# A change to a kernel

A Trainium2 kernel in raw Bass. Each change is traced through the code before it is run; then its result is given, and at the end why.

## The inputs

From the reference program:

~~~python
kernel_name = 'mk_gnn_preln_d1_gnn_r32_f8d3ec'
~~~

The reference program's inputs, by name, type and shape:

~~~text
x: float32 [50000, 128]
src: int32 [25000]
dst: int32 [25000]
L0_gnn_W1_0: float32 [256, 128]
L0_gnn_b1_0: float32 [128]
L0_gnn_W2_0: float32 [128, 128]
L0_gnn_b2_0: float32 [128]
L0_gnn_ln_g0: float32 [128]
L0_gnn_ln_b0: float32 [128]
L0_gnn_W1_1: float32 [256, 128]
L0_gnn_b1_1: float32 [128]
L0_gnn_W2_1: float32 [128, 128]
L0_gnn_b2_1: float32 [128]
L0_gnn_ln_g1: float32 [128]
L0_gnn_ln_b1: float32 [128]
~~~

## The kernel

This version passes the check below. Parts that the changes do not touch are left out, as marked.

~~~python
from contextlib import ExitStack
import concourse.bass as bass
from concourse import mybir
F32 = mybir.dt.float32
BF16 = mybir.dt.bfloat16
I32 = mybir.dt.int32
ALU = mybir.AluOpType
ACT = mybir.ActivationFunctionType
AX = mybir.AxisListType
P = 128
EPS = 1e-5
SLOPE = 0.01
HALO = 8
WIDE = P + 2 * HALO
K = 4
RX = 4
RM = 3
RB = 3
RW = 6
RO = 3
RC = 3
RH = 4
RP = 3
W = 112
PARTS = 3
def build(nc, x, src, dst, weights, out):
    N, D = x.shape
    E = src.shape[0]
    NODE_TILES = -(-N // P)
    ROW = 2 * P
    PAIRS = -(-E // ROW)
    EDGE_TILES = 2 * PAIRS
    NPAD = -(-N // (4 * P)) * 4 * P
    SUM_TILES = NPAD // P + 1
    GROUPS = EDGE_TILES // K
    assert EDGE_TILES % K == 0
    COLS = K * P
    SLOTS = GROUPS * COLS
    SPAN = HALO + ROW + HALO
    NODE_GROUPS = NPAD // COLS
    assert NODE_GROUPS == 2 * GROUPS
    LINE = 16
    LINES = NODE_TILES // LINE + 1
    STARTS = LINES * LINE
    PB, CB = P.bit_length() - 1, LINE.bit_length() - 1
    AHEAD = 448
    LAST = N - P
    h_dram = [nc.dram_tensor(f"h{l}_rows", [NPAD, D], F32, kind="Internal").ap() for l in range(2)]
    sums_dram = nc.dram_tensor("sums_rows", [SUM_TILES * P, D], F32, kind="Internal").ap()
    dst_dram = nc.dram_tensor("dst_lines", [EDGE_TILES, WIDE], F32, kind="Internal").ap()
    count_dram = nc.dram_tensor("counts", [EDGE_TILES, PARTS, P], BF16, kind="Internal").ap()
    b_dram = nc.dram_tensor("b_rows", [SLOTS + P, D + 1], F32, kind="Internal").ap()
    part_dram = nc.dram_tensor("dst_parts", [2, EDGE_TILES, WIDE], BF16, kind="Internal").ap()
    starts_dram = nc.dram_tensor("starts", [STARTS], I32, kind="Internal").ap()
    with ExitStack() as ctx:
        def sb(name, shape, dt=F32):
            return ctx.enter_context(nc.sbuf_tensor(name, shape, dt))
        def sem(name):
            return ctx.enter_context(nc.semaphore(name))
        def per_layer(name):
            return [sem(f"{name}{l}") for l in range(2)]
        e_h1T = sb("e_h1T", [P, GROUPS, COLS])
        h1_flat = e_h1T[:, :, :].rearrange("p g c -> p (g c)")
        def over(g, shape):
            size = 1
            for n in shape[1:]:
                size *= n
            view = h1_flat[0:shape[0], g * COLS:g * COLS + size]
            names = "abc"[0:len(shape) - 1]
            sizes = {name: n for name, n in zip(names, shape[1:])}
            return view.rearrange(f"p ({' '.join(names)}) -> p {' '.join(names)}", **sizes)
        ident = sb("ident", [P, P])
# ... lines 73 to 97 left out
        LINE_OUT = 16 * (3 + PARTS)
# ... lines 99 to 136 left out
        psum = [ctx.enter_context(nc.psum_tensor(f"psum{i}", [P, K, P], F32)) for i in range(8)]
# ... lines 138 to 152 left out
        MASKS = 9
        CONSTS = 11
        COLS_MADE = 2
# ... lines 156 to 189 left out
        NODE_V = [5, 7, 8]
        EDGE_V, EDGE_T = 13, 6
# ... lines 192 to 197 left out
        RT = 4
# ... lines 199 to 204 left out
        e_yT = sb("e_yT", [P, COLS])
        e_zs = sb("e_zs", [P, COLS])
        e_v = sb("e_v", [P, 2, COLS])
        e_yn = sb("e_yn", [P, K, D])
        e_rows = sb("e_rows", [P, RP, K, D + 1])
        w_win = sb("w_win", [P, RW, K, D + 1])
        w_rel = sb("w_rel", [P, RW, K])
        w_oh = sb("w_oh", [P, RH, K, P])
        w_out = sb("w_out", [P, RO, K, D])
        x_ring = [e_x[:, c, 0, :, :] for c in range(RX)] + [w_out[:, c, :, :] for c in range(RO)] + [e_zs[:, :].rearrange("p (k d) -> p k d", k=K)]
        RQ = RX + RO + 1
        n_stats = sb("n_stats", [P, 12, 6])
# ... lines 217 to 226 left out
        n_shift = sb("n_shift", [P, 12])
# ... lines 228 to 230 left out
        rows_out = [sem(f"rows_out_{k}") for k in range(RP)]
        win_in = [sem(f"win_in_{k}") for k in range(RW)]
# ... lines 233 to 239 left out
        z_summed, z_sloped, z_made, hid_made = per_layer("z_summed"), sem("z_sloped"), sem("z_made"), per_layer("hid_made")
        m_summed, m_made, same_made = sem("m_summed"), sem("m_made"), per_layer("same_made")
        y_summed, yT_copied = per_layer("y_summed"), per_layer("yT_copied")
        y_turned, y_normed = sem("y_turned"), sem("y_normed")
# ... lines 244 to 247 left out
        nodes_sloped, nodes_raised = sem("nodes_sloped"), sem("nodes_raised")
        rel_made, oh_made = per_layer("rel_made"), per_layer("oh_made")
        placed, nodes_made = per_layer("placed"), sem("nodes_made")
        hi_turned, hi_copied = sem("hi_turned"), sem("hi_copied")
        b_h, b_z, b_m, b_e, b_f, b_p = psum[0], psum[1], psum[2], psum[5], psum[6], psum[7]
        b_y = (psum[3], psum[4])
        def flat(bank):
            return bank[:, :, :].rearrange("p a b -> p (a b)")
        b_line = [flat(b)[:, 0:2 * WIDE] for b in (psum[1], psum[2])]
        def wait_apart(eng, semaphore, value):
            eng.wait_ge(semaphore, value)
            eng.sem_inc(waited, 1)
        def sp_general(sp):
            def node_step(k, base, n):
                table = x if k == 0 else sums_dram
                sp.dma_start(g_rows[:, 0, :], table[bass.ds(base, P), :]).then_inc(node_in[k], 16)
                if k == 2:
                    sp.dma_start(g_x[:, :], x[bass.ds(base, P), :]).then_inc(node_in[k], 16)
                wait_apart(sp, node_vector[k], NODE_V[k] * n + NODE_V[k])
                target = (h_dram[0], h_dram[1], out)[k]
                sp.dma_start(target[bass.ds(base, P), :], g_node[:, 4, :]).then_inc(node_out[k], 16)
                wait_apart(sp, node_out[k], 16 * n + 16)
            sp.wait_ge(weights_made, 1)
# ... lines 271 to 280 left out
        def pool_general(pool):
# ... lines 282 to 285 left out
            for l in range(2):
                pool.wait_ge(node_out[l], 16 * NODE_TILES)
                pool.wait_ge(sums_zeroed, 16 * (l + 1))
                with pool.Fori(0, EDGE_TILES) as t:
                    wait_apart(pool, edge_vector[l], EDGE_V * t + 7)
                    for c, table in enumerate((h_dram[l][0:N, :], h_dram[l][0:N, :], sums_dram)):
                        pool.indirect_dma_start(g_rows[:, c, :], None, table,
                                                bass.IndirectOffsetOnAxis(g_idx[:, c:c + 1], 0)).then_inc(edge_in[l], 16)
                    wait_apart(pool, edge_vector[l], EDGE_V * t + EDGE_V)
                    pool.indirect_dma_start(sums_dram, bass.IndirectOffsetOnAxis(g_idx[:, 2:3], 0),
                                            g_msg[:, 1, :], None).then_inc(edge_out[l], 16)
                    wait_apart(pool, edge_out[l], 16 * t + 16)
        def scalar_general(act):
            act.wait_ge(weights_made, 1)
            for k in range(3):
                with act.Fori(0, NODE_TILES) as n:
                    act.wait_ge(node_vector[k], NODE_V[k] * n + 2)
                    nc.scalar.activation(g_root[:, 0:1], g_mean[:, 1:2], ACT.Sqrt,
                                         bias=eps_col[:, 0:1]).then_inc(node_root[k], 1)
        def vector_general(dve):
            dve.wait_ge(blanks_made, 4)
            def node_steps(k, n, steps):
                def step(ins):
                    steps[0] += 1
                    ins.then_inc(node_vector[k], 1)
                    wait_apart(dve, node_vector[k], NODE_V[k] * n + steps[0])
# ... lines 312 to 331 left out
                def step(ins):
                    count[0] += 1
                    ins.then_inc(edge_vector[l], 1)
                    wait_apart(dve, edge_vector[l], EDGE_V * t + count[0])
# ... lines 336 to 367 left out
        def tensor_general(pe):
            for l in range(2):
                with pe.Fori(0, EDGE_TILES) as t:
                    def after(dve_steps):
                        pe.wait_ge(edge_vector[l], EDGE_V * t + dve_steps)
                    after(1)
                    nc.tensor.transpose(psum[0][:, 0, :], g_key[:, :], ident[:, :]).then_inc(edge_tensor[l], 1)
                    pe.wait_ge(edge_in[l], 48 * t + 48)
                    for c in range(2):
# ... lines 377 to 380 left out
                    nc.tensor.matmul(psum[2][:, 0, :], g_hT[:, 1, :], w1[l][:, 1, :], start=False,
                                     stop=True).then_inc(edge_tensor[l], 1)
                    after(10)
                    nc.tensor.transpose(psum[3][:, 0, :], g_hid[:, 1, :], ident[:, :]).then_inc(edge_tensor[l], 1)
                    after(11)
                    nc.tensor.matmul(psum[4][:, 0, :], g_hidT[:, :], w2[l][:, :], start=True,
                                     stop=True).then_inc(edge_tensor[l], 1)
                    after(12)
                    nc.tensor.matmul(psum[5][:, 0, :], g_same[:, 0, :], g_msg[:, 0, :], start=True,
                                     stop=True).then_inc(edge_tensor[l], 1)
        R0, R1 = 6, 4
        LINE_AHEAD = 0
        STEPS = (GROUPS + R0 + 4, GROUPS + R1 + 5)
        def active(g):
            return 0 <= g < GROUPS
        def uses(g, ring):
            return g // ring + 1
        def in_layer(l, g, ring, total):
            return uses(g, ring) + (len(range(g % ring, total, ring)) if l == 1 else 0)
        def need(eng, semaphore, count):
            if count > 0:
                eng.wait_ge(semaphore, count)
        def load_nodes(eng, to, w, signal):
            first = w * COLS
            if first + COLS <= N:
                eng.dma_start(to[:, :, :], x[first:first + COLS, :].rearrange("(j p) d -> p j d", p=P)).then_inc(signal, 16)
            else:
                whole = (N - first) // P
                for j in range(whole):
                    eng.dma_start(to[:, j, :], x[first + j * P:first + (j + 1) * P, :]).then_inc(signal, 16)
                eng.dma_start(to[0:N % P, whole, :], x[N - N % P:N, :]).then_inc(signal, 16)
        def loads_of(w):
            first = w * COLS
            return 16 if first + COLS <= N else 16 * ((N - first) // P + 1)
        def store_nodes(eng, l, w):
            first = w * COLS
            signal, rows = (stored[0][w % RO], w_out[:, w % RO, :, :]) if l == 0 else (stored[1][w % RQ], x_ring[w % RQ])
            if l == 0 or first + COLS <= N:
                eng.dma_start((h_dram[1], out)[l][first:first + COLS, :].rearrange("(j p) d -> p j d", p=P), rows).then_inc(signal, 16)
            else:
                whole = (N - first) // P
                eng.dma_start(out[first:first + whole * P, :].rearrange("(j p) d -> p j d", p=P), rows[:, 0:whole, :]).then_inc(signal, 16)
                eng.dma_start(out[N - N % P:N, :], rows[0:N % P, whole, :]).then_inc(signal, 16)
        def all_stored(l, slot):
            ring = (RO, RQ)[l]
            return 16 * len(range(slot, NODE_GROUPS, ring)) + (16 if l == 1 and slot == (NODE_GROUPS - 1) % ring else 0)
        def line_parts(b):
            return e_line[0:2, b % RB, :, :].rearrange("p k c -> p (k c)").bitcast(BF16)[:, 0:K * WIDE]
        def windows(u):
            return range(2 * u, 2 * u + 2) if active(u) else ()
        def store_rows(eng, l, r):
            eng.wait_ge(rows_made[l], r + 1)
            eng.dma_start(b_dram[r * COLS:(r + 1) * COLS, :].rearrange("(k p) d -> p k d", p=P),
                          e_rows[:, r % RP, :, :]).then_inc(rows_out[r % RP], 16)
        def sp_fast(sp):
            starts = [sp.alloc_register(f"start_{j}") for j in range(K)]
            def load_line(l, b):
                need(sp, same_made[0] if l == 0 else line_spread, b - RB + 1)
                if l == 1 and b < RB:
                    sp.wait_ge(same_made[0], GROUPS)
                if l == 0:
                    sp.dma_start(e_line[:, b % RB, :, :].rearrange("p k c -> p (k c)"),
                                 dst_dram[b * K:(b + 1) * K, :].rearrange("k c -> (k c)").partition_broadcast(P)).then_inc(line_in[b % RB], 16)
                else:
                    sp.dma_start(line_parts(b), part_dram[:, b * K:(b + 1) * K, :].rearrange("h k c -> h (k c)")).then_inc(line_in[b % RB], 16)
            def load_count(l, q):
                if q >= RC:
                    if l == 0:
                        sp.wait_ge(y_summed[0], max(q - RC, 1))
                    else:
                        sp.wait_ge(m_finished, q - RC + 1)
                elif l == 1:
                    sp.wait_ge(y_summed[0], GROUPS)
                tiles = count_dram[q * K:(q + 1) * K, :, :]
                if l == 0:
                    sp.dma_start(e_count[0:PARTS, q % RC, :].rearrange("c (k i) -> c k i", k=K), tiles.rearrange("k c i -> c k i")).then_inc(count_in[q % RC], 16)
                else:
                    sp.dma_start(e_count[:, q % RC, 0:P], tiles.rearrange("k c i -> (k c) i")).then_inc(count_in[q % RC], 16)
            def load_windows(l, u):
                last = min(u + 1, GROUPS - 1)
                for q in range(max(last - RP + 1, 0), last + 1):
                    sp.wait_ge(rows_out[q % RP], 16 * in_layer(l, q, RP, GROUPS))
                for w in windows(u):
                    need(sp, placed[l], w - RW + 1)
                    if l == 1 and w < RW:
                        sp.wait_ge(placed[0], NODE_GROUPS)
                    sp.load(starts, start_row[0:1, w * K:(w + 1) * K])
                    for j in range(K):
                        at = sp.snap(starts[j], min_val=0, max_val=E)
                        sp.dma_start(w_win[0:W, w % RW, j, :], b_dram[bass.ds(at, W), :]).then_inc(win_in[w % RW], 16)
            sp.wait_ge(parts_cast, 1)
            for h in range(2):
                halves = part_dram[h, :, :].rearrange("(p a) c -> p a c", a=2)
                for a in range(2):
                    sp.dma_start(halves[:, a, :], part_rows[h][:, a * P:a * P + WIDE]).then_inc(parts_out, 16)
            for s in range(-2, STEPS[0] + 1):
                if s == 4:
                    sp.wait_ge(consts_made, 1)
                    for k in range(K):
                        sp.dma_start(b2_block[k * PARTS:(k + 1) * PARTS, k, :], bias_rows[:, 1, :]).then_inc(block_out, 16)
                    sp.dma_start(w_win[W:W + 1, :, :, 0:D].rearrange("p w k d -> p (w k) d"), const_rows[0:1, 0, :].unsqueeze(1).to_broadcast([1, RW * K, D])).then_inc(const_out, 16)
                if active(s + LINE_AHEAD):
                    load_line(0, s + LINE_AHEAD)
                if active(s - 1):
                    load_count(0, s - 1)
                for w in windows(s - R0 - 5):
                    sp.wait_ge(nodes_made, w + 1)
                    store_nodes(sp, 0, w)
                if active(s - R0 - 2):
                    load_windows(0, s - R0 - 2)
                if active(s - R0):
                    store_rows(sp, 0, s - R0)
            for s in range(-2, STEPS[1] + 1):
                if active(s + 2):
                    load_line(1, s + 2)
                if active(s - 2):
                    load_count(1, s - 2)
                if s == -2:
                    sp.wait_ge(parts_out, 64)
                    sp.wait_ge(placed[0], NODE_GROUPS)
                    sp.dma_start(w_win[W:W + 1, :, :, 0:D].rearrange("p w k d -> p (w k) d"), const_rows[0:1, 1, :].unsqueeze(1).to_broadcast([1, RW * K, D])).then_inc(const_out, 16)
                if active(s - R1 - 2):
                    load_windows(1, s - R1 - 2)
            for slot in range(RQ):
                sp.wait_ge(stored[1][slot], all_stored(1, slot))
        def gather_first(pool, g):
            for k in range(K):
                c = g * K + k
                pool.indirect_dma_start(e_x[:, g, 0, k, :], None, x, bass.IndirectOffsetOnAxis(first_dst[:, c:c + 1], 0)).then_inc(xi_in[g], 16)
            if g == 0:
                pool.wait_ge(first_src_in, 16)
            for k in range(K):
                c = g * K + k
                pool.indirect_dma_start(e_x[:, g, 1, k, :], None, x, bass.IndirectOffsetOnAxis(first_src[:, c:c + 1], 0)).then_inc(xj_in[g], 16)
        def gather(pool, l, g):
            table = x if l == 0 else h_dram[1][0:N, :]
            slot = g % RX
            if l == 0:
                need(pool, normed, g - RX + 1)
                need(pool, i_normed, g - RX + 1)
                for k in range(K):
                    pool.indirect_dma_start(e_x[:, slot, 0, k, :], None, table,
                                            bass.IndirectOffsetOnAxis(dst_idx[:, g * K + k:g * K + k + 1], 0)).then_inc(xi_in[slot], 16)
            else:
                need(pool, z_made, g - RX + 1)
                if g < RX:
                    pool.wait_ge(normed, GROUPS)
            for k in range(K):
                pool.indirect_dma_start(e_x[:, slot, 1, k, :], None, table,
                                        bass.IndirectOffsetOnAxis(src_cols[:, g * K + k:g * K + k + 1], 0)).then_inc(xj_in[slot], 16)
        def pool_fast(pool):
            for g in range(RX, GROUPS):
                gather(pool, 0, g)
            for slot in range(RO):
                pool.wait_ge(stored[0][slot], all_stored(0, slot))
            for s in range(-2, STEPS[1] + 1):
                if active(s + 2):
                    gather(pool, 1, s + 2)
                for w in windows(s - R1 - 5):
                    pool.wait_ge(nodes_made, NODE_GROUPS + w + 1)
                    pool.wait_ge(x_in[w % RQ], 16 * uses(w, RQ) + loads_of(w) - 16)
                    pool.tensor_tensor(x_ring[w % RQ], t_ring[w % RT], x_ring[w % RQ], ALU.add).then_inc(nodes_raised, 1)
        def columns(s):
            lo = 0 if active(s - 5) else 4
            hi = 12 if active(s) else 4
            return lo, hi
        norms = [s for s in range(STEPS[0]) if columns(s)[0] < columns(s)[1]]
        def scalar_fast(act):
            def take_nodes(w):
                act.wait_ge(placed[0], w + 1)
                if w >= RO:
                    act.wait_ge(stored[0][w % RO], 16 * uses(w - RO, RO))
                nc.scalar.activation(w_out[:, w % RO, :, :], b_p[:, :, :], ACT.Copy).then_inc(nodes_made, 1)
            def raise_nodes(w):
                act.wait_ge(placed[1], w + 1)
                act.wait_ge(nodes_made, NODE_GROUPS + max(w - 1, 0))
                nc.scalar.activation(e_v[:, w % 2, :], flat(b_p), ACT.Copy).then_inc(nodes_sloped, 1)
            def mark_last(l, r):
                if r >= RP:
                    act.wait_ge(rows_out[r % RP], 16 * in_layer(l, r - RP, RP, GROUPS))
                elif l == 1:
                    act.wait_ge(rows_out[r], 16 * len(range(r, GROUPS, RP)))
                return nc.scalar.activation(e_rows[:, r % RP, :, D], last_cols[:, r * K:(r + 1) * K], ACT.Copy)
            for s in range(STEPS[0]):
# ... lines 565 to 572 left out
                if active(g2):
                    act.wait_ge(m_summed, g2 + 1)
                    need(act, y_summed[0], g2 - RM + 1)
                    nc.scalar.activation(e_m[:, g2 % RM, :, :], b_m[:, :, :], ACT.Copy).then_inc(m_made, 1)
                if active(g1):
                    act.wait_ge(hj_turned, g1 + 1)
                    need(act, z_summed[0], g1)
                    nc.scalar.activation(e_hT[:, 1, :], flat(b_h), ACT.Relu).then_inc(hj_copied, 1)
                if active(t):
                    act.wait_ge(y_summed[0], t + 1)
                    need(act, y_turned, t)
                    nc.scalar.activation(e_yT[:, :], flat(b_y[t % 2]), ACT.Copy).then_inc(yT_copied[0], 1)
                if active(g1):
                    act.wait_ge(hi_turned, g1 + 1)
                    nc.scalar.activation(e_hT[:, 0, :], flat(b_h), ACT.Relu).then_inc(hi_copied, 1)
                if s in norms:
                    lo, hi = columns(s)
                    c = norms.index(s)
                    act.wait_ge(vars_made, c + 1)
                    need(act, inv_made[0], c)
                    nc.scalar.activation(n_root[:, lo:hi], n_var[:, lo:hi], ACT.Sqrt, bias=eps_col[:, 0:1],
                                         scale=1.0 / D).then_inc(rooted[0], 1)
                for w in windows(u)[0:1]:
                    take_nodes(w)
                if active(n):
                    act.wait_ge(shift_made, norms.index(s) + 1)
                    need(act, n_turned, n)
                    for k in range(K):
                        last = nc.scalar.activation(e_yn[:, k, :], b_e[:, k, :], ACT.Identity, bias=n_shift[:, k:k + 1],
                                                    scale=n_inv[:, k:k + 1])
                    last.then_inc(y_normed, 1)
                if active(g1):
                    act.wait_ge(z_summed[0], g1 + 1)
                    need(act, hid_made[0], g1)
                    nc.scalar.activation(e_zs[:, :], flat(b_z), ACT.Identity, bias=slope_b1[:, 0:1], scale=SLOPE).then_inc(z_sloped, 1)
                if active(r):
                    mark_last(0, r)
                    act.wait_ge(rows_summed, r + 1)
                    nc.scalar.activation(e_rows[:, r % RP, :, 0:D], b_f[:, :, :], ACT.Copy).then_inc(rows_made[0], 1)
                if active(n):
                    act.wait_ge(n_turned, n + 1)
                    need(act, leaked, n)
                    nc.scalar.activation(e_v[:, 0, :], flat(b_f), ACT.Identity, bias=high_b[:, 0:1], scale=vec_col[:, 2:3])
                    nc.scalar.activation(e_v[:, 1, :], flat(b_f), ACT.Identity, bias=low_b[:, 0:1],
                                         scale=slope_g[:, 0:1]).then_inc(scaled, 1)
                for w in windows(u)[1:2]:
                    take_nodes(w)
            def load_x(w):
                if w >= RQ:
                    act.wait_ge(stored[1][w % RQ], 16 * uses(w - RQ, RQ))
                elif w < RX:
                    act.wait_ge(i_normed, GROUPS)
                elif w < RX + RO:
                    act.wait_ge(stored[0][w - RX], all_stored(0, w - RX))
                else:
                    act.wait_ge(hid_made[0], GROUPS)
                load_nodes(act, x_ring[w % RQ], w, x_in[w % RQ])
            for s in range(STEPS[1] + 1):
# ... lines 631 to 646 left out
                if active(t):
                    act.wait_ge(y_summed[1], t + 1)
                    need(act, m_finished, t)
                    if t == 0:
                        act.wait_ge(y_turned, GROUPS)
                    nc.scalar.activation(e_yT[:, :], flat(b_y[t % 2]), ACT.Copy).then_inc(yT_copied[1], 1)
                if active(y):
                    act.wait_ge(squared, y + 1)
# ... lines 655 to 661 left out
        def vector_fast(dve):
            def one_hot(l, w):
                dve.wait_ge(win_in[w % RW], 64 * in_layer(l, w, RW, NODE_GROUPS))
                need(dve, placed[l], w - RH + 1)
                if l == 1 and w < RH:
                    dve.wait_ge(placed[0], NODE_GROUPS)
                nc.vector.tensor_scalar(w_rel[0:W, w % RW, :], w_win[0:W, w % RW, :, D], group_neg[0:W, w:w + 1], None,
                                        ALU.add).then_inc(rel_made[l], 1)
                dve.wait_ge(rel_made[l], w + 1)
                nc.vector.tensor_tensor(w_oh[0:W, w % RH, :, :], node_iota[0:W, :, :],
                                        w_rel[0:W, w % RW, :].unsqueeze(2).to_broadcast([W, K, P]), ALU.is_equal).then_inc(oh_made[l], 1)
            def same(l, m):
                if l == 0:
# ... lines 675 to 691 left out
                def step(ins):
                    hands[0] += 1
                    ins.then_inc(row_hand, 1)
                    dve.wait_ge(row_hand, hands[0])
# ... lines 696 to 715 left out
            for s in range(STEPS[0]):
# ... lines 717 to 721 left out
                    dve.wait_ge(xi_in[s % RX], 64 * uses(s, RX))
                    dve.wait_ge(xj_in[s % RX], 64 * uses(s, RX))
                    for c in range(2):
                        for k in range(K):
                            of_x = nc.vector.bn_stats(n_stats[:, 4 + 4 * c + k, :], e_x[:, s % RX, c, k, :])
                    of_x.then_inc(stats_made, 1)
                if active(n):
                    dve.wait_ge(y_turned, n + 1)
                    for k in range(K):
                        of_y = nc.vector.bn_stats(n_stats[:, k, :], b_e[:, k, :])
                    of_y.then_inc(stats_made, 1)
                if lo < hi:
                    c = norms.index(s)
                    dve.wait_ge(stats_made, min(s + 1, GROUPS) + max(n + 1, 0))
                    nc.vector.tensor_tensor(n_gap[:, lo:hi], n_stats[:, lo:hi, 1], n_stats[:, lo:hi, 4], ALU.subtract)
                    nc.vector.tensor_tensor(n_sum[:, lo:hi], n_stats[:, lo:hi, 1], n_stats[:, lo:hi, 4], ALU.add)
                    nc.vector.tensor_tensor(n_part[:, lo:hi], n_stats[:, lo:hi, 2], n_stats[:, lo:hi, 5], ALU.add).then_inc(sums_made, 1)
                    dve.wait_ge(sums_made, c + 1)
                    nc.vector.scalar_tensor_tensor(n_gap2[:, lo:hi], n_gap[:, lo:hi], D / 4.0, n_gap[:, lo:hi], ALU.mult,
# ... lines 741 to 744 left out
                if active(v):
                    dve.wait_ge(scaled, v + 1)
                    if v == 0:
                        dve.wait_ge(parts_out, 64)
                    nc.vector.tensor_tensor(e_h1T[:, v, :], e_v[:, 0, :], e_v[:, 1, :], ALU.max).then_inc(leaked, 1)
                if active(g2):
                    same(0, g2)
                if lo < hi:
                    dve.wait_ge(rooted[0], c + 1)
                    if active(n - 1):
                        dve.wait_ge(y_normed, n)
                    if active(g1):
                        dve.wait_ge(i_normed, s)
# ... lines 758 to 770 left out
                if active(g1):
                    dve.wait_ge(z_sloped, g1 + 1)
                    need(dve, m_summed, g1)
                    nc.vector.scalar_tensor_tensor(e_hidT[:, :], flat(b_z), vec_col[:, 0:1], e_zs[:, :], ALU.add,
                                                   ALU.max).then_inc(hid_made[0], 1)
            def leaky_nodes(w):
                dve.wait_ge(nodes_sloped, w + 1)
                need(dve, nodes_raised, w - RT + 1)
                if w == 0:
                    dve.wait_ge(z_summed[0], GROUPS)
                p_all = e_v[:, w % 2, :].rearrange("p (k d) -> p k d", k=K)
                nc.vector.scalar_tensor_tensor(t_ring[w % RT], p_all, SLOPE, p_all, ALU.mult, ALU.max).then_inc(nodes_made, 1)
            for s in range(STEPS[1]):
                n, o, u = s - R1, s - R1 - 3, s - R1 - 5
# ... lines 785 to 795 left out
                if active(s):
                    dve.wait_ge(z_summed[1], s + 1)
                    dve.wait_ge(xj_in[s % RX], 64 * in_layer(1, s, RX, GROUPS))
                    need(dve, hid_made[1], s)
                    if s == 0:
                        dve.wait_ge(m_summed, GROUPS)
                    nc.vector.tensor_tensor(z_rows[:, :, :], b_h[:, :, :], e_x[:, s % RX, 1, :, :], ALU.add).then_inc(z_made, 1)
                    dve.wait_ge(z_made, s + 1)
                    need(dve, y_summed[1], s - RM + 1)
                    if s == 0:
                        dve.wait_ge(y_summed[0], GROUPS)
                    nc.vector.scalar_tensor_tensor(e_m[:, s % RM, :, :], z_rows[:, :, :], SLOPE, z_rows[:, :, :],
                                                   ALU.mult, ALU.max).then_inc(hid_made[1], 1)
                    same(1, s)
                for w in windows(o):
                    one_hot(1, w)
        def tensor_fast(pe):
            def place(l, w):
                pe.wait_ge(oh_made[l], w + 1)
                if l == 0:
                    need(pe, nodes_made, w)
                    if w == 0:
                        pe.wait_ge(const_out, 16)
                else:
                    need(pe, nodes_sloped, w)
                    if w == 0:
                        pe.wait_ge(nodes_made, NODE_GROUPS)
                        pe.wait_ge(const_out, 32)
                for j in range(K):
                    last = nc.tensor.matmul(b_p[:, j, :], w_oh[0:W + 1, w % RH, j, :], w_win[0:W + 1, w % RW, j, 0:D], start=True,
                                            stop=True)
                last.then_inc(placed[l], 1)
            def sum_same(l, y, made):
                def add_same(g, k, lo, hi, bank, at, stop):
                    return nc.tensor.matmul(flat(b_y[bank % 2])[:, at:at + hi - lo], e_m[:, g % RM, k, :], e_same[:, g % RM, k, lo:hi],
                                            start=False, stop=stop)
                need(pe, yT_copied[l], y - 1)
                if l == 1 and y < 2:
                    pe.wait_ge(yT_copied[0], GROUPS)
                if l == 0:
                    if y == 0:
                        pe.wait_ge(consts_made, 1)
                    pe.wait_ge(count_in[y % RC], 16 * uses(y, RC))
                    nc.tensor.matmul(flat(b_y[y % 2]), bias_rows[:, 0, :], e_count[0:PARTS, y % RC, :], start=True, stop=False)
                else:
                    nc.tensor.matmul(flat(b_y[y % 2]), zero_row[0:1, 0:P], zero_row[0:1, :], start=True, stop=False)
                pe.wait_ge(made, y + 1)
                pe.wait_ge(same_made[l], y + 1)
                if y:
                    add_same(y, 0, 0, HALO, y - 1, COLS - HALO, True).then_inc(y_summed[l], 1)
                add_same(y, 0, HALO, WIDE, y, 0, False)
                if y:
                    add_same(y - 1, K - 1, WIDE - HALO, WIDE, y, 0, False)
                for k in range(1, K - 1):
                    add_same(y, k, 0, WIDE, y, k * P - HALO, False)
                last = add_same(y, K - 1, 0, WIDE - HALO, y, (K - 1) * P - HALO, y == GROUPS - 1)
                if y == GROUPS - 1:
                    last.then_inc(y_summed[l], 1)
            for s in range(STEPS[0]):
                g1, g2, y, t, n, r, u = s - 1, s - 2, s - 3, s - 4, s - 5, s - R0, s - R0 - 4
                if active(g2):
                    need(pe, m_made, g2)
                    pe.wait_ge(hid_made[0], g2 + 1)
                    for k in range(K):
                        last = nc.tensor.matmul(b_m[:, k, :], e_hidT[:, k * P:k * P + P], w2[0][:, :], start=True, stop=True)
                    last.then_inc(m_summed, 1)
                if active(g1):
                    pe.wait_ge(normed, g1 + 1)
# ... lines 864 to 866 left out
                    last.then_inc(hj_turned, 1)
                if active(y):
                    sum_same(0, y, m_made)
                if active(g1):
                    pe.wait_ge(i_normed, g1 + 1)
                    pe.wait_ge(hj_copied, g1 + 1)
                    for k in range(K):
                        last = nc.tensor.transpose(b_h[:, k, :], e_n[:, 0, k, :], ident[:, :])
                    last.then_inc(hi_turned, 1)
                for w in windows(u)[0:1]:
                    place(0, w)
                if active(g1):
                    need(pe, hid_made[0], g1)
                    nc.tensor.matmul(flat(b_z), w1[0][:, 1, :], e_hT[:, 1, :], start=True, stop=False)
                    pe.wait_ge(hi_copied, g1 + 1)
                    nc.tensor.matmul(flat(b_z), w1d[0][:, :], e_hT[:, 0, :], start=False, stop=True).then_inc(z_summed[0], 1)
                if active(r):
                    pe.wait_ge(leaked, r + 1)
                    need(pe, rows_made[0], r)
                    for k in range(K):
                        last = nc.tensor.matmul(b_f[:, k, :], e_h1T[:, r, k * P:k * P + P], w1[1][:, 1, :], start=True, stop=True)
                    last.then_inc(rows_summed, 1)
                for w in windows(u)[1:2]:
                    place(0, w)
                if active(n):
                    pe.wait_ge(y_normed, n + 1)
                    need(pe, rows_made[0], n)
                    for k in range(K):
                        last = nc.tensor.transpose(b_f[:, k, :], e_yn[:, k, :], ident[:, :])
                    last.then_inc(n_turned, 1)
                if active(t):
                    pe.wait_ge(yT_copied[0], t + 1)
                    need(pe, y_normed, t)
                    for k in range(K):
                        last = nc.tensor.transpose(b_e[:, k, :], e_yT[:, k * P:k * P + P], ident[:, :])
                    last.then_inc(y_turned, 1)
            for s in range(STEPS[1]):
                y, t, u = s - 1, s - 3, s - R1 - 4
                if active(s):
                    pe.wait_ge(line_in[s % RB], 16 * in_layer(1, s, RB, GROUPS))
                    need(pe, same_made[1], s)
                    if s == 0:
                        pe.wait_ge(m_made, GROUPS)
                        pe.wait_ge(hid_made[0], GROUPS)
                    for h in range(2):
                        last = nc.tensor.matmul(b_line[h], part_weights[:, :], line_parts(s)[:, h * 2 * WIDE:(h + 1) * 2 * WIDE], start=True, stop=True)
                    last.then_inc(line_spread, 1)
                    need(pe, z_made, s)
                    if s == 0:
                        pe.wait_ge(hi_copied, GROUPS)
                        pe.wait_ge(leaked, GROUPS)
                    for k in range(K):
                        last = nc.tensor.matmul(b_h[:, k, :], e_h1T[:, s, k * P:k * P + P], w1d[1][:, :], start=True, stop=True)
                    last.then_inc(z_summed[1], 1)
                for w in windows(u)[0:1]:
                    place(1, w)
                if active(t):
                    need(pe, rows_made[1], t)
                    if t == 0:
                        pe.wait_ge(y_normed, GROUPS)
                    pe.wait_ge(count_in[t % RC], 16 * in_layer(1, t, RC, GROUPS))
                    if t == 0:
                        pe.wait_ge(block_out, 16 * K)
                    nc.tensor.matmul(flat(b_e), e_count[:, t % RC, 0:P], b2_block[:, :, :].rearrange("p k d -> p (k d)"), start=True, stop=False)
                    pe.wait_ge(yT_copied[1], t + 1)
                    for k in range(K):
                        last = nc.tensor.matmul(b_e[:, k, :], e_yT[:, k * P:k * P + P], w2c[:, :], start=False, stop=(k == K - 1))
# ... lines 934 to 1065 left out
            def step(ins):
                hands[0] += 1
                ins.then_inc(hand, 1)
                dve.wait_ge(hand, hands[0])
# ... lines 1070 to 1182 left out
def kernel(x, src, dst, L0_gnn_W1_0, L0_gnn_b1_0, L0_gnn_W2_0, L0_gnn_b2_0, L0_gnn_ln_g0, L0_gnn_ln_b0,
# ... lines 1184 to 1192 left out
    for name, a in given.items():
        a = _np.ascontiguousarray(a)
        arrays[f"in_{name}"] = a
        aps[name] = nc.dram_tensor(f"in_{name}", a.shape, mybir.dt.from_np(a.dtype), kind="ExternalInput").ap()
    out = nc.dram_tensor("out", list(aps["x"].shape), F32, kind="ExternalOutput").ap()
# ... lines 1198 to 1202 left out
~~~

## The check

Each version is built for the chip and then run in the instruction-level simulator with its race detector on. The run must end, and the outputs must be finite and agree with the reference within bounds. A version can fail by a data race, a semaphore race, a deadlock, NaN or inf, wrong values, a read of memory that it has not written, or a refusal by the build. The simulator fills memory that was never written with NaN and refuses most reads of bytes that still belong to an earlier tile.

## Change 1, to the kernel above

~~~diff
--- before.py
+++ after.py
@@ -254,6 +254,10 @@
         def flat(bank):
             return bank[:, :, :].rearrange("p a b -> p (a b)")
         b_line = [flat(b)[:, 0:2 * WIDE] for b in (psum[1], psum[2])]
+        def b_turn(g):
+            return b_e if g < GROUPS - 2 else (b_m, b_h)[g - (GROUPS - 2)]
+        def b_place(l, w):
+            return b_z if l == 0 and w >= NODE_GROUPS - 6 and w % 2 else b_p
         def wait_apart(eng, semaphore, value):
             eng.wait_ge(semaphore, value)
             eng.sem_inc(waited, 1)
@@ -391,6 +395,10 @@
         R0, R1 = 6, 4
         LINE_AHEAD = 0
         STEPS = (GROUPS + R0 + 4, GROUPS + R1 + 5)
+        ACT_ROWS = GROUPS - 4
+        ACT_WINDOWS = GROUPS - 2
+        OWN_BANK = GROUPS - 2
+        LATE = GROUPS + 2
         def active(g):
             return 0 <= g < GROUPS
         def uses(g, ring):
@@ -432,8 +440,24 @@
             eng.wait_ge(rows_made[l], r + 1)
             eng.dma_start(b_dram[r * COLS:(r + 1) * COLS, :].rearrange("(k p) d -> p k d", p=P),
                           e_rows[:, r % RP, :, :]).then_inc(rows_out[r % RP], 16)
+        def rows_landed(eng, l, u):
+            last = min(u + 1, GROUPS - 1)
+            for q in range(max(last - RP + 1, 0), last + 1):
+                eng.wait_ge(rows_out[q % RP], 16 * in_layer(l, q, RP, GROUPS))
+        def load_window(eng, starts, l, w):
+            need(eng, placed[l], w - RW + 1)
+            if l == 1 and w < RW:
+                eng.wait_ge(placed[0], NODE_GROUPS)
+            eng.load(starts, start_row[0:1, w * K:(w + 1) * K])
+            for j in range(K):
+                at = eng.snap(starts[j], min_val=0, max_val=E)
+                eng.dma_start(w_win[0:W, w % RW, j, :], b_dram[bass.ds(at, W), :]).then_inc(win_in[w % RW], 16)
         def sp_fast(sp):
             starts = [sp.alloc_register(f"start_{j}") for j in range(K)]
+            def load_windows(l, u):
+                rows_landed(sp, l, u)
+                for w in windows(u)[0:1 if l == 0 and u >= ACT_WINDOWS else 2]:
+                    load_window(sp, starts, l, w)
             def load_line(l, b):
                 need(sp, same_made[0] if l == 0 else line_spread, b - RB + 1)
                 if l == 1 and b < RB:
@@ -456,18 +480,6 @@
                     sp.dma_start(e_count[0:PARTS, q % RC, :].rearrange("c (k i) -> c k i", k=K), tiles.rearrange("k c i -> c k i")).then_inc(count_in[q % RC], 16)
                 else:
                     sp.dma_start(e_count[:, q % RC, 0:P], tiles.rearrange("k c i -> (k c) i")).then_inc(count_in[q % RC], 16)
-            def load_windows(l, u):
-                last = min(u + 1, GROUPS - 1)
-                for q in range(max(last - RP + 1, 0), last + 1):
-                    sp.wait_ge(rows_out[q % RP], 16 * in_layer(l, q, RP, GROUPS))
-                for w in windows(u):
-                    need(sp, placed[l], w - RW + 1)
-                    if l == 1 and w < RW:
-                        sp.wait_ge(placed[0], NODE_GROUPS)
-                    sp.load(starts, start_row[0:1, w * K:(w + 1) * K])
-                    for j in range(K):
-                        at = sp.snap(starts[j], min_val=0, max_val=E)
-                        sp.dma_start(w_win[0:W, w % RW, j, :], b_dram[bass.ds(at, W), :]).then_inc(win_in[w % RW], 16)
             sp.wait_ge(parts_cast, 1)
             for h in range(2):
                 halves = part_dram[h, :, :].rearrange("(p a) c -> p a c", a=2)
@@ -483,12 +495,14 @@
                     load_line(0, s + LINE_AHEAD)
                 if active(s - 1):
                     load_count(0, s - 1)
+                if active(s - R0 - 2) and s - R0 - 2 >= ACT_WINDOWS:
+                    load_windows(0, s - R0 - 2)
                 for w in windows(s - R0 - 5):
                     sp.wait_ge(nodes_made, w + 1)
                     store_nodes(sp, 0, w)
-                if active(s - R0 - 2):
+                if active(s - R0 - 2) and s - R0 - 2 < ACT_WINDOWS:
                     load_windows(0, s - R0 - 2)
-                if active(s - R0):
+                if active(s - R0) and s - R0 < ACT_ROWS:
                     store_rows(sp, 0, s - R0)
             for s in range(-2, STEPS[1] + 1):
                 if active(s + 2):
@@ -546,11 +560,16 @@
             return lo, hi
         norms = [s for s in range(STEPS[0]) if columns(s)[0] < columns(s)[1]]
         def scalar_fast(act):
+            starts = [act.alloc_register(f"act_start_{j}") for j in range(K)]
             def take_nodes(w):
                 act.wait_ge(placed[0], w + 1)
                 if w >= RO:
                     act.wait_ge(stored[0][w % RO], 16 * uses(w - RO, RO))
-                nc.scalar.activation(w_out[:, w % RO, :, :], b_p[:, :, :], ACT.Copy).then_inc(nodes_made, 1)
+                nc.scalar.activation(w_out[:, w % RO, :, :], b_place(0, w)[:, :, :], ACT.Copy).then_inc(nodes_made, 1)
+                late = w - 2 * (ACT_WINDOWS - 2)
+                if late >= 0 and late < 2:
+                    rows_landed(act, 0, GROUPS - 1)
+                    load_window(act, starts, 0, 2 * (ACT_WINDOWS + late) + 1)
             def raise_nodes(w):
                 act.wait_ge(placed[1], w + 1)
                 act.wait_ge(nodes_made, NODE_GROUPS + max(w - 1, 0))
@@ -598,7 +617,7 @@
                     act.wait_ge(shift_made, norms.index(s) + 1)
                     need(act, n_turned, n)
                     for k in range(K):
-                        last = nc.scalar.activation(e_yn[:, k, :], b_e[:, k, :], ACT.Identity, bias=n_shift[:, k:k + 1],
+                        last = nc.scalar.activation(e_yn[:, k, :], b_turn(n)[:, k, :], ACT.Identity, bias=n_shift[:, k:k + 1],
                                                     scale=n_inv[:, k:k + 1])
                     last.then_inc(y_normed, 1)
                 if active(g1):
@@ -609,6 +628,8 @@
                     mark_last(0, r)
                     act.wait_ge(rows_summed, r + 1)
                     nc.scalar.activation(e_rows[:, r % RP, :, 0:D], b_f[:, :, :], ACT.Copy).then_inc(rows_made[0], 1)
+                    if r >= ACT_ROWS:
+                        store_rows(act, 0, r)
                 if active(n):
                     act.wait_ge(n_turned, n + 1)
                     need(act, leaked, n)
@@ -728,7 +749,7 @@
                 if active(n):
                     dve.wait_ge(y_turned, n + 1)
                     for k in range(K):
-                        of_y = nc.vector.bn_stats(n_stats[:, k, :], b_e[:, k, :])
+                        of_y = nc.vector.bn_stats(n_stats[:, k, :], b_turn(n)[:, k, :])
                     of_y.then_inc(stats_made, 1)
                 if lo < hi:
                     c = norms.index(s)
@@ -813,7 +834,9 @@
             def place(l, w):
                 pe.wait_ge(oh_made[l], w + 1)
                 if l == 0:
-                    need(pe, nodes_made, w)
+                    need(pe, nodes_made, w if b_place(0, w - 1) is b_place(0, w) else w - 1)
+                    if b_place(0, w) is b_z:
+                        pe.wait_ge(hid_made[0], GROUPS)
                     if w == 0:
                         pe.wait_ge(const_out, 16)
                 else:
@@ -822,7 +845,7 @@
                         pe.wait_ge(nodes_made, NODE_GROUPS)
                         pe.wait_ge(const_out, 32)
                 for j in range(K):
-                    last = nc.tensor.matmul(b_p[:, j, :], w_oh[0:W + 1, w % RH, j, :], w_win[0:W + 1, w % RW, j, 0:D], start=True,
+                    last = nc.tensor.matmul(b_place(l, w)[:, j, :], w_oh[0:W + 1, w % RH, j, :], w_win[0:W + 1, w % RW, j, 0:D], start=True,
                                             stop=True)
                 last.then_inc(placed[l], 1)
             def sum_same(l, y, made):
@@ -851,6 +874,16 @@
                 last = add_same(y, K - 1, 0, WIDE - HALO, y, (K - 1) * P - HALO, y == GROUPS - 1)
                 if y == GROUPS - 1:
                     last.then_inc(y_summed[l], 1)
+            def turn_sums(t):
+                pe.wait_ge(yT_copied[0], t + 1)
+                if t < OWN_BANK:
+                    need(pe, y_normed, t)
+                else:
+                    pe.wait_ge(m_made, GROUPS)
+                    pe.wait_ge(hi_copied, GROUPS)
+                for k in range(K):
+                    last = nc.tensor.transpose(b_turn(t)[:, k, :], e_yT[:, k * P:k * P + P], ident[:, :])
+                last.then_inc(y_turned, 1)
             for s in range(STEPS[0]):
                 g1, g2, y, t, n, r, u = s - 1, s - 2, s - 3, s - 4, s - 5, s - R0, s - R0 - 4
                 if active(g2):
@@ -873,8 +906,9 @@
                     for k in range(K):
                         last = nc.tensor.transpose(b_h[:, k, :], e_n[:, 0, k, :], ident[:, :])
                     last.then_inc(hi_turned, 1)
-                for w in windows(u)[0:1]:
-                    place(0, w)
+                if s < LATE:
+                    for w in windows(u)[0:1]:
+                        place(0, w)
                 if active(g1):
                     need(pe, hid_made[0], g1)
                     nc.tensor.matmul(flat(b_z), w1[0][:, 1, :], e_hT[:, 1, :], start=True, stop=False)
@@ -886,20 +920,22 @@
                     for k in range(K):
                         last = nc.tensor.matmul(b_f[:, k, :], e_h1T[:, r, k * P:k * P + P], w1[1][:, 1, :], start=True, stop=True)
                     last.then_inc(rows_summed, 1)
-                for w in windows(u)[1:2]:
-                    place(0, w)
+                if s < LATE:
+                    for w in windows(u)[1:2]:
+                        place(0, w)
+                if active(t) and t >= OWN_BANK:
+                    turn_sums(t)
                 if active(n):
                     pe.wait_ge(y_normed, n + 1)
                     need(pe, rows_made[0], n)
                     for k in range(K):
                         last = nc.tensor.transpose(b_f[:, k, :], e_yn[:, k, :], ident[:, :])
                     last.then_inc(n_turned, 1)
-                if active(t):
-                    pe.wait_ge(yT_copied[0], t + 1)
-                    need(pe, y_normed, t)
-                    for k in range(K):
-                        last = nc.tensor.transpose(b_e[:, k, :], e_yT[:, k * P:k * P + P], ident[:, :])
-                    last.then_inc(y_turned, 1)
+                if active(t) and t < OWN_BANK:
+                    turn_sums(t)
+                if s >= LATE:
+                    for w in windows(u):
+                        place(0, w)
             for s in range(STEPS[1]):
                 y, t, u = s - 1, s - 3, s - R1 - 4
                 if active(s):
@@ -908,6 +944,8 @@
                     if s == 0:
                         pe.wait_ge(m_made, GROUPS)
                         pe.wait_ge(hid_made[0], GROUPS)
+                        pe.wait_ge(y_normed, GROUPS)
+                        pe.wait_ge(nodes_made, NODE_GROUPS)
                     for h in range(2):
                         last = nc.tensor.matmul(b_line[h], part_weights[:, :], line_parts(s)[:, h * 2 * WIDE:(h + 1) * 2 * WIDE], start=True, stop=True)
                     last.then_inc(line_spread, 1)
~~~

### Trace

1. Hunks in order.
- `b_turn(g)`: transposed sums go to b_e, or to b_m (psum[2]) for g=G-2 and b_h (psum[0]) for g=G-1 (G = GROUPS). `b_place`: odd layer-0 windows from 2G-6 up use b_z (psum[1]), others b_p.
- Constants: ACT_ROWS=G-4, ACT_WINDOWS=G-2, OWN_BANK=G-2, LATE=G+2.
- `rows_landed` and `load_window` are factored out. SP loads only the even window for u>=G-2, loads before storing nodes there, and stores rows only for r<G-4.
- ACT: new registers, `take_nodes` reads `b_place`, loads windows 2G-3 and 2G-1, stores rows r>=G-4, and y_normed reads `b_turn`.
- DVE: bn_stats reads `b_turn`.
- PE `place`: parity-aware nodes_made wait, plus hid_made for b_z. `turn_sums` is new and moves ahead of the n transposes for t>=G-2. Both places move to the end of the step for s>=LATE. Layer 1, s=0, gains waits on y_normed and nodes_made.

2. Banks of `b_turn`. Does b_m or b_h still have a user at t=G-2 or G-1? b_m is written by the m matmuls and read by the ACT copy that signals m_made. `pe.wait_ge(m_made, GROUPS)` covers every read. b_h is read by the hj and hi copies, and `pe.wait_ge(hi_copied, GROUPS)` comes after both on strict-FIFO ACT. m_made G is reached at ACT step s=G+1 and hi_copied G at s=G, both before s=G+2, so neither wait blocks. Layer 1 reuses psum[1], psum[2] and b_h after the added `pe.wait_ge(y_normed, GROUPS)`. y_normed follows n_shift, which needs DVE's statistics, so both readers are covered.

3. Banks of `b_place`. For w=2G-6 (b_p), w-1=2G-7 is also b_p, so the wait is nodes_made w. For 2G-5 (b_z) the wait is w-1=2G-6, and hid_made G closes the z reads: DVE's hid op waits z_sloped. For 2G-4 (b_p) the wait is 2G-5, so 2G-6 has been taken. For 2G-3 the wait is 2G-4, so 2G-5 has been taken. Two alternating banks are safe. Layer 1's `nodes_made, NODE_GROUPS` frees b_z.

4. ACT window loads. `late` is 0 or 1 at w=2G-8 and 2G-7, loading 2G-3 and 2G-1. `need(placed[0], w-5)` gives 2G-8 and 2G-6. `take_nodes` has already waited for 2G-7 and 2G-6, so neither blocks. Slot w%6 holds the window just placed out. win_in increments for one slot from SP and ACT are separated by placed, so no wait mixes them. The original fill of start_row is in left-out lines. ACT is behind SP's use of it through win_in, oh_made and placed.

5. Rows on ACT. `store_rows(act, 0, r)` waits rows_made r+1, signalled by the activation just before it on ACT. Slot reuse is guarded by `mark_last`, which waits rows_out. `rows_landed(act, 0, G-1)` needs rows up to G-1, stored at ACT step G+5, before take_nodes(2G-8) at G+6. No block on itself.

6. SP order. At s=G+6, window 2G-4 needs row G-1 and placed 2G-9 before nodes 2G-10 and 2G-9 are stored. Placing window 2G-10 needs node 2G-11 taken, which needs node 2G-14 stored at s=G+4. At s=G+7, window 2G-2 needs placed 2G-7, hence node 2G-9 taken, hence node 2G-12 stored at s=G+5. The reordering on SP alone makes no cycle.

7. Moved places. PE has `u = s - R0 - 4 = s-10` and `n = s-5`. For s>=LATE its order is: row matmuls, `turn_sums`, `if active(n): pe.wait_ge(y_normed, n + 1)` with the transposes, then `place(0, w)` for both windows. What does ACT need before it signals y_normed n+1? ACT's printed order within a step is the sqrt, then `for w in windows(u)[0:1]: take_nodes(w)`, then `if active(n):` with the y_normed activations. `take_nodes` begins with `act.wait_ge(placed[0], w + 1)`.

8. ACT's u and n are set in left-out lines; can they be fixed from printed ones? ACT's layer-0 loop is `range(STEPS[0])`, last s=G+9, and the only printed layer-0 calls of `take_nodes` lie in that loop. Window group G-1 must be taken by then, so a constant offset for u is at most 10: ACT takes a group in the step that PE places it, or earlier. For n, `columns(s)` opens the y columns by `active(s - 5)`, and ACT uses `norms.index(s)`, so n=s-5.

9. Trip at s=G+2, with G=10 as an example: s=12, u=2, n=7. PE placed group 1 (windows 2, 3) in step 11, so placed[0]=4. In step 12, ACT reaches take_nodes(4) and waits for placed[0]>=5. Its y_normed for n=7, giving 8, comes after that on the same in-order queue. PE in step 12 waits y_normed>=8 before the n transposes, and window 4 is placed only after them. PE waits on ACT and ACT on PE. No other instruction increments placed[0] or y_normed. Before the change, `place` for the first window stood ahead of the n block, so this cycle did not exist.

10. Does it depend on G? n is active up to s=G+4, where u=G-6. The cycle exists if G-6>=0. G itself is not printed as a number, but printed lines give it: with E=25000, PAIRS is 98, EDGE_TILES 196 and G 49. For G=5, groups would be placed only from s=10, after the last n step (9), and no cycle arises. Then the `if s < LATE` branches (s<7) would never have a window, so the split in the code would be pointless. A window in those branches needs u>=0 at s=G+1, which means G>=9. That points to a size at which the cycle is met.

11. Could an earlier fault come first? For G>=8 the cycle starts at s=G+2. The `b_place` changes and ACT window loads act later (s>=G+6), and ACT row stores begin at r=G-4, s=G+2, after the blocked take_nodes. The first `turn_sums` with a new bank, t=G-2, falls in that same step and is ordered as in step 2.

12. Weighing: the bank sharing and moved DMAs close on their waits. The moved places give a circular wait between PE and ACT that holds on every schedule once G is at least 6. The forecast is a deadlock; the remaining doubt is ACT's unprinted u.

Verdict before the run: it deadlocks (chance of passing: 14 in 100).

### Result

The version deadlocked.

~~~text
DeadlockException: Deadlock detected!
simulate(): machine quiescent with 6 timeline(s) still parked — deadlock:
  Core 0: ACT waits for PE, PE waits for ACT.
  The program has branches, so an instruction said to be still to come may never run.
  Core 0: ACT is stuck at I-11367 (EventSemaphore, just before kernel.py:568): placed0 (Sem247) is 82 and must be >= 83. PE I-21138 (Matmult, kernel.py:848) would add 1, but comes 9 instructions after I-21128, where PE is stuck; 15 more instructions would add to it.
  Core 0: PE is stuck at I-21128 (EventSemaphore, just before kernel.py:932): y_normed (Sem228) is 46 and must be >= 47. ACT I-11374 (Activation, kernel.py:620) would add 1, but comes 6 instructions after I-11367, where ACT is stuck; 2 more instructions would add to it.
  Core 0: PL is stuck at I-8315 (EventSemaphore, just before kernel.py:543): stored0_0 (Sem185) is 448 and must be >= 528. SP I-3390 (DMACopy, kernel.py:427) would add 16, but comes 22 instructions after I-3323, where SP is stuck; 4 more instructions would add to it.
  Core 0: SP is stuck at I-3323 (DMACopy, kernel.py:427): nodes_made (Sem249) is 82 and must be >= 83. ACT I-11368 (Activation, kernel.py:568) would add 1, but comes 1 instruction after I-11367, where ACT is stuck; 113 more instructions would add to it.
  Core 0: DVE is stuck at I-15769 (TensorTensor, kernel.py:770): scaled (Sem230) is 46 and must be >= 47. ACT I-11384 (Activation, kernel.py:637) would add 1, but comes 12 instructions after I-11367, where ACT is stuck; 2 more instructions would add to it.
~~~

## Trying a fix

Step 9 found this cycle: ACT's placed0 wait, 82 against 83, is `take_nodes(82)`; PE's y_normed wait, 46 against 47, is n=46. Both belong to s=51, which is LATE with GROUPS 49. ACT must take both late windows last, as PE now places them.

~~~diff
--- before.py
+++ after.py
@@ -612,5 +612,5 @@
                     nc.scalar.activation(n_root[:, lo:hi], n_var[:, lo:hi], ACT.Sqrt, bias=eps_col[:, 0:1],
                                          scale=1.0 / D).then_inc(rooted[0], 1)
-                for w in windows(u)[0:1]:
+                for w in windows(u)[0:1 if s < LATE else 0]:
                     take_nodes(w)
                 if active(n):
@@ -637,5 +637,5 @@
                     nc.scalar.activation(e_v[:, 1, :], flat(b_f), ACT.Identity, bias=low_b[:, 0:1],
                                          scale=slope_g[:, 0:1]).then_inc(scaled, 1)
-                for w in windows(u)[1:2]:
+                for w in windows(u)[1 if s < LATE else 0:2]:
                     take_nodes(w)
             def load_x(w):
~~~

From s=51 ACT signals y_normed, rows_made and scaled before it waits for placed0, matching PE's order; window 83 still follows the taking of 82. SP's stores use windows taken one step earlier. Windows 95 and 97 are now loaded at the end of ACT's step 55, likely one step before DVE needs them. The remaining risk is a fault in the shared banks or in ACT's loads, hidden until now; the printed waits cover both. Chance of passing: 87 in 100.

The patched version passed the check.

The run confirms that taking both windows after the n work ends the cycle; it was not run on a chip. The patch cures it without a wait, giving up ACT's early first take from s=51. "ACT must take both late windows last" is too strong: the second already stood last, and the first need only follow `rows_made`. "Windows 95 and 97 are now loaded at the end": 97 already was. The one-step lead rests on left-out lines, and with one constant offset for DVE it cannot hold for both windows, since 95 belongs to group 47 and 97 to group 48.

## Why change 1 failed

The rule, from the code: ACT and PE each issue in order, so a wait must not stand ahead of a signal that its own signaller needs first. Before the change, PE's first `place` stood ahead of the n block, as ACT's first take did. A chip would hang too: the Trainium skill's TensorE page gives ACT a strict FIFO and lets PE pull forward only LDWEIGHTS, while its MATMULs stay in order.

The trace in hindsight. The forecast of a deadlock was right, and step 9 decided it. Step 8 rested on left-out lines: ACT's u was bounded from the loop's last trip, and n was taken from `columns(s)`. The message bears both out at s=51. Step 10's size is confirmed: G is 49, well above 6. Step 11's claim that the cycle begins at s=G+2 matches. The bank sharing and moved DMAs, followed in steps 2 to 6, stand in the patched version, which passed; only the load of window 95 comes later in its step, with `take_nodes(90)`.

To carry over. When one engine's work is moved later within a software-pipelined step, compare its new order of waits and signals with the partner engine's unchanged order in that same step. Run the first step at which the move takes effect with both loop indices filled in.
